# A change to a kernel

A Trainium2 kernel in raw Bass. Each change is traced through the code before it is run; then its result is given, and at the end why.

## The inputs

From the reference program:

~~~python
kernel_name = 'mk_vit_tower_cls_d1_tok_img768_r4_6aee12'
~~~

The reference program's inputs, by name, type and shape:

~~~text
x: float32 [64, 3, 224, 224]
cls_tok: float32 [1, 1, 192]
L0_tok_ln1_g: float32 [768]
L0_tok_ln1_b: float32 [768]
L0_tok_W_proj: float32 [768, 192]
L0_tok_b_proj: float32 [192]
L0_tok_ln2_g: float32 [192]
L0_tok_ln2_b: float32 [192]
L0_tok_pos_embedding: float32 [1, 197, 192]
L0_tok_cls_token: float32 [1, 1, 192]
L0_attn_qkv_w: float32 [2304, 192]
L0_attn_proj_w: float32 [192, 768]
L0_attn_proj_b: float32 [192]
L0_attn_tab_kv: float32 [30, 64]
L0_attn_tab_kh: float32 [30, 64]
L0_attn_tab_vv: float32 [30, 64]
L0_attn_tab_vh: float32 [30, 64]
L0_ffn_w_fc_sh: float32 [192, 192]
L0_ffn_w_proj_sh: float32 [192, 192]
L0_ffn_w1: float32 [8, 192, 192]
L0_ffn_w2: float32 [8, 192, 192]
L0_ffn_router_w: float32 [8, 192]
L0_ffn_balance_bias: float32 [8]
~~~

## The kernel

This version passes the check below. Parts that the changes do not touch are left out, as marked.

~~~python
import numpy as np
import concourse.bass as bass
from concourse import mybir
from contextlib import ExitStack
fp32 = mybir.dt.float32
fp32r = mybir.dt.float32r
ALU = mybir.AluOpType
ACT = mybir.ActivationFunctionType
AX = mybir.AxisListType
B, CH, IMG, PATCH = 64, 3, 224, 16
SIDE = IMG // PATCH
NTOK = SIDE * SIDE + 2
DIM = 192
PDIM = PATCH * PATCH * CH
HEADS, HD = 12, 64
PAIRS = HEADS // 2
EXPERTS = 8
EPS = 1e-5
SCALE = HD ** -0.5
GB = 8
GROUPS = B // GB
GT = GB * NTOK
HALF = NTOK // 2
TILES = 2 * GB
PRIMED = 1
C0, C1 = 128, DIM - 128
class Steps:
    def __init__(self, eng, sem, base=0):
        self.eng, self.sem, self.base, self.n = eng, sem, base, 0
# ... lines 30 to 44 left out
    def sem(self, name):
        return self.ctx.enter_context(self.nc.semaphore(f"{self.stage}_{name}"))
def view(ap, dims, offset=0):
    return bass.AP(tensor=ap.tensor, offset=ap.offset + offset, ap=[list(ap.ap[0])] + [list(d) for d in dims])
# ... lines 49 to 53 left out
def tokens_stage(nc, x, cls_tok, ln1_g, ln1_b, w_proj, b_proj, ln2_g, ln2_b, pos, cls_token, hidden0):
    P = GB * SIDE
# ... lines 56 to 61 stand in the diff
        normed = m.sb("normed", [P, 2, PDIM])
# ... lines 63 to 67 left out
        g2, b2 = m.sb("g2", [P, DIM]), m.sb("b2", [P, DIM])
        posb = m.sb("posb", [P, SIDE, DIM])
        eps = m.sb("eps", [128, 1])
        stat1, mv1 = m.sb("stat1", [P, SIDE, CH, 6]), m.sb("mv1", [P, SIDE, 2])
# ... lines 72 to 74 left out
        rows = m.sb("rows", [P, 2, SIDE, DIM])
        cls = m.sb("cls", [B, 2, DIM])
        clsp = m.sb("clsp", [B, DIM])
        ident = m.sb("ident", [128, 128])
# ... lines 79 to 84 stand in the diff
        dve_step, pool_step, passed = m.sem("dve_step"), m.sem("pool_step"), m.sem("passed")
# ... lines 86 to 89 left out
        rows_normed, rows_made = m.sem("rows_normed"), m.sem("rows_made")
        rows_out = [m.sem(f"rows_out{s}") for s in range(2)]
        b1x_made, cls_made, cls_out, posb_made = m.sem("b1x_made"), m.sem("cls_made"), m.sem("cls_out"), m.sem("posb_made")
        x_rows = x.rearrange("b c (r p) w -> c r b (p w)", p=PATCH)
        hid_rows = hidden0[:, 2:NTOK, :].rearrange("b (r w) d -> r b (w d)", w=SIDE)
        WEIGHTS, CONSTS = 4, 2 + 1 + 3
        with nc.Block() as block:
            @block.sync
            def _(sp):
                for s in (*rows_out, turned, patchT_made, y_made, rows_normed):
                    sp.sem_inc(s, PRIMED)
# ... lines 101 to 107 stand in the diff
                for g in range(SLOTS):
                    load(g)
                for g in range(GROUPS):
# ... lines 111 to 119 stand in the diff
                def deviation1(n):
# ... lines 121 to 149 left out
            def _(pool):
# ... lines 151 to 163 left out
                nc.gpsimd.tensor_tensor(cls[:, 1, :], cls[:, 1, :], clsp[:, :], ALU.add).then_inc(cls_made, 1)
                nc.gpsimd.tensor_tensor(posb[:, :, :], posb[:, :, :],
                                        view(b2[:, :], [[0, SIDE], [1, DIM]]), ALU.add).then_inc(posb_made, 1)
# ... lines 167 to 181 stand in the diff
                nc.vector.memset(eps[:, :], EPS).then_inc(eps_made, 1)
                dve.wait_ge(weights_in, 16 * WEIGHTS)
# ... lines 184 to 186 left out
                def statistics1(s, wv):
                    px = view(pixels[:, s, 0, :], [[IMG, CH * PATCH], [1, PATCH]], wv * PATCH)
                    for c in range(CH):
                        ins = nc.vector.bn_stats(stat1[:, wv, c, :], view(pixels[:, s, c, :], [[IMG, PATCH], [1, PATCH]], wv * PATCH))
                    return ins
# ... lines 192 to 196 left out
                def scale_shift1(st, n):
                    dve.wait_ge(sd1_made, n)
                    st.did(nc.vector.reciprocal(rstd1[:, :, :], rstd1[:, :, :]))
                    st.settle()
# ... lines 201 to 209 stand in the diff
                nc.vector.tensor_tensor(bias[:, :], y_bank[0][0:P, 0:DIM], bias[:, :], ALU.add)
# ... lines 211 to 216 left out
                for g in range(GROUPS):
# ... lines 218 to 224 stand in the diff
                        if wv:
# ... lines 226 to 244 left out
                    if g >= 2:
                        dve.wait_ge(rows_out[s], 16 * (g // 2) + PRIMED)
# ... lines 247 to 254 stand in the diff
                pe.wait_ge(b1x_made, 1)
# ... lines 256 to 288 left out
def attention_stage(nc, hidden0, qkv_w, proj_w, proj_b, tab_kv, tab_kh, tab_vv, tab_vh, hidden1):
    ROWS = 30
    EXT = 32
    WIDE = 72
    NG = 30
    CLSG = 15
    HC = 396
    UNIT = TILES
    STEPS = PAIRS * UNIT
    TURN, FIRST, LAST = 8, 16, 16
    VALUES = GB
    STATS, DEVIATION = 40, 72
    RING = 4
    with ExitStack() as ctx:
        m = Memory(nc, ctx, "att")
        xres = m.sb("xres", [HALF, 2, TILES, DIM])
        norm = m.sb("norm", [HALF, 4, DIM])
        x0h, x0l, x1 = (m.sb(n, [128, GT], fp32r) for n in ("x0h", "x0l", "x1"))
        w0h, w0l, w1h, w1l = (m.sb(n, [128, 3, PAIRS, 128], fp32r) for n in ("w0h", "w0l", "w1h", "w1l"))
        pw = m.sb("pw", [128, PAIRS, DIM])
        pbias = m.sb("pbias", [HALF, DIM])
        q2 = m.sb("q2", [128, GT])
        qx, kx = m.sb("qx", [128, 2, 2, GT]), m.sb("kx", [128, 2, 2, GT])
        vx = m.sb("vx", [HALF, TILES, 2, 160])
        oT = m.sb("oT", [128, 2, GT])
        rx = m.sb("rx", [96, 2, GT])
        tq = m.sb("tq", [128, NG, WIDE])
        tv = m.sb("tv", [96, NG, 128])
        tabT = m.sb("tabT", [128, 2, ROWS])
        onehot = m.sb("onehot", [EXT, 1 + 15 * SIDE])
        rowhot = view(norm[0:EXT, 0, :], [[1, 1 + 15 * SIDE]])
        ident = m.sb("ident", [128, 128])
# ... lines 321 to 325 left out
        p_bank = [m.bank(f"p{i}") for i in range(RING)]
        s_bank = [m.bank(f"s{i}") for i in range(2)]
# ... lines 328 to 339 stand in the diff
            m.sem("scores"), m.sem("peaks"), m.sem("exps"), m.sem("probs"), m.sem("turned"), m.sem("probT_made"),
            m.sem("outs"), m.sem("outs_used"))
        inverted = m.sem("inverted")
        hidden_out = m.sem("hidden_out")
        h0_tiles = hidden0.rearrange("b (h p) d -> p (b h) d", p=HALF)
        h1_tiles = hidden1.rearrange("b (h p) d -> p (b h) d", p=HALF)
        QROWS = 3 * HEADS * HD
# ... lines 347 to 363 left out
                    [(14 - r, SIDE * (r - 12)) for r in range(12, 15)]]
# ... lines 365 to 371 stand in the diff
        raw_lo, raw_hi = (QROWS // 128 - RAW) * DIM, (QROWS // 128 - RAW) * DIM + HEADS * HD
        raw_p0, raw_p1 = q2[:, raw_lo:raw_hi], rx[0:C1, 0, 0:HEADS * HD]
        def first_jobs(p):
# ... lines 375 to 380 stand in the diff
        COST = {"turn": [10] * TURN, "first": [9] * 8 + [8, 8, 8, 5] + [8, 8, 8, 4] + [10] * VALUES,
# ... lines 382 to 419 left out
        before = {"first": "opening", "middle": "middle", "last": "middle"}
# ... lines 421 to 436 left out
        with nc.Block() as block:
            @block.sync
# ... lines 439 to 446 stand in the diff
                        sp.dma_start(tv[half + p:half + p + n, a:a + na, 64 * head:64 * head + 64],
# ... lines 448 to 454 left out
                    rows_of(16, 14, 0, 1, tab_vh, 15, 0)
# ... lines 456 to 461 stand in the diff
                            sp.wait_ge(free[bank], through(base_of(g + 1, v), v, "last", -1, LAST - 1, bank) + PRIMED)
                        else:
                            sp.wait_ge(free[bank], through(base_of(g, "last"), "last", "last", PAIRS - 1, LAST - 1, bank) + PRIMED)
                    sp.dma_start(h1_tiles[:, bass.ds(g * TILES, TILES), :], xres[:, s, :, :]).then_inc(hidden_out, 16)
# ... lines 466 to 475 left out
            def _(pool):
# ... lines 477 to 492 left out
                for half in range(2):
                    for i, tab in enumerate((tab_kv, tab_kh)):
                        with nc.allow_non_contiguous_dma(reason="a small table, transposed"):
# ... lines 496 to 504 stand in the diff
                        pool.wait_ge(inverted, g * STEPS + i + 1)
                        nc.gpsimd.tensor_tensor(prob[:, i % 2, :, :], prob[:, i % 2, :, :],
                                                view(total[:, i % 2, :], [[1, 2], [0, NTOK]]), ALU.mult).then_inc(probs, 1)
# ... lines 508 to 513 left out
                with pool.Fori(0, GROUPS // 2) as pair:
                    for s in range(2):
# ... lines 516 to 537 stand in the diff
                    k, s = order[v][kind, p, j], p % 2
                    if kind == "last" or (kind == "first" and 12 <= j < 16):
                        return
                    bank = p_bank[k % RING]
                    act.wait_ge(full[k % RING], base + k // RING + 1)
                    if kind == "turn":
                        cols = slice(j * NTOK, (j + 1) * NTOK)
                        nc.scalar.activation(x0h[:, cols], bank[:, 0:NTOK], ACT.Copy)
                        nc.scalar.activation(x1[0:C1, cols], bank[0:C1, NTOK:2 * NTOK], ACT.Copy).then_inc(high_made, 1)
                        return
                    elif j < 4:
                        cols = slice(j * HC, (j + 1) * HC)
                        nc.scalar.activation(view(q2[:, :], [[1, HC // NTOK], [GB, NTOK]], j * HC // NTOK),
                                             bank[:, 0:HC].rearrange("p (b n) -> p b n", n=NTOK), ACT.Copy, scale=SCALE)
                        nc.scalar.activation(qx[0:64, s, 0, cols], bank[0:64, 0:HC], ACT.Copy, scale=SCALE)
                        ins = nc.scalar.activation(qx[64:128, s, 1, cols], bank[64:128, 0:HC], ACT.Copy, scale=SCALE)
                    elif j < 8:
                        cols = slice((j - 4) * HC, (j - 3) * HC)
                        nc.scalar.activation(kx[0:64, s, 0, cols], bank[0:64, 0:HC], ACT.Copy)
                        ins = nc.scalar.activation(kx[64:128, s, 1, cols], bank[64:128, 0:HC], ACT.Copy)
                    elif j < 12:
                        first, n = ROWSPAN[j - 8]
                        for src, lo, head in ((32, 64, 0), (0, 32, 1)):
                            ins = nc.scalar.activation(view(qx[lo:lo + 32, s, head, :], [[NTOK, GB], [1, n]], first),
                                                       by_image(bank[src:src + 32, :], n), ACT.Copy)
                    else:
                        b = j - FIRST
                        if v != "opening":
                            act.wait_ge(outs, g * STEPS + (p - 1) * UNIT + 2 * b + 2)
                        ins = nc.scalar.activation(
                            view(vx[:, 2 * b:2 * b + 2, :, :], [[160, 4], [96, 2], [1, HD]]),
                            view(bank[0:HALF, :], [[128, 4], [HD, 2], [1, HD]]), ACT.Copy)
                    ins.then_inc(free[k % RING], 1)
# ... lines 571 to 575 left out
                def group(g, s, v):
                    base = base_of(g, v)
                    for i in range(STEPS):
# ... lines 579 to 589 left out
                        for j in spreads[v][i]:
                            job(base, g, v, *j)
# ... lines 592 to 601 stand in the diff
                    turned_out((GROUPS - 1) * STEPS + i, i)
# ... lines 603 to 609 stand in the diff
                dve.wait_ge(hid_in[0], 16)
# ... lines 611 to 613 left out
                st.settle_apart(passed)
# ... lines 615 to 655 stand in the diff
                                                      ALU.subtract, ALU.mult)
# ... lines 657 to 663 left out
                def job(base, g, gs, v, kind, p, j):
# ... lines 665 to 703 left out
                    elif kind == "last":
# ... lines 705 to 710 left out
                        dst = xres[:, gs if p >= 0 else 1 - gs, 2 * (j - 8):2 * (j - 7), :]
                        ins = nc.vector.tensor_tensor(dst, bank[0:HALF, 0:2 * DIM].rearrange("p (t d) -> p t d", t=2),
                                                      dst, ALU.add)
                    else:
# ... lines 715 to 723 stand in the diff
                    nc.vector.tensor_copy(view(rx[ext:ext + 32, p % 2, :], [[GB, NTOK]], b), o_bank[ext:ext + 32, 0:NTOK]
                                          ).then_inc(outs_used, 1)
# ... lines 726 to 729 left out
                def group(g, s, v):
                    st = Steps(dve, dve_step, STARTED + g * PER_GROUP)
                    base = base_of(g, v)
                    for i in range(STEPS):
                        n = g * STEPS + i
# ... lines 735 to 744 stand in the diff
                            if STATS <= i < STATS + TILES:
# ... lines 746 to 755 left out
                                    ins.then_inc(mv_made, 1)
# ... lines 757 to 782 stand in the diff
                    else:
                        cols = slice(128 * t, 128 * t + 128)
# ... lines 785 to 798 stand in the diff
                def job(base, g, v, kind, p, j):
# ... lines 800 to 870 left out
                def weigh(n, i, base, v):
                    j = i - 3
                    p, b, head = j % STEPS // UNIT, j % UNIT // 2, j % 2
                    M, v0 = (128, 32) if head else (96, 0)
                    if j >= 0 and p % 2 == 0 and head == 0:
                        k = order[v]["first", p, FIRST + b]
                        pe.wait_ge(free[k % RING], through(base, v, "first", p, FIRST + b, k % RING) + PRIMED)
                    pe.wait_ge(probT_made, n - 3 + 1)
                    if not isinstance(n, int) or n >= 4:
                        pe.wait_ge(outs_used, n - 3)
                    for k in range(2):
                        ins = nc.tensor.matmul(o_bank[0:M, 0:NTOK], vx[:, 2 * b + k, p % 2, v0:v0 + M],
                                               probT[:, j % 2, k * NTOK:(k + 1) * NTOK],
                                               start=(k == 0), stop=(k == 1))
                    ins.then_inc(outs, 1)
                def group(g, s, v):
                    base = base_of(g, v)
                    for i in range(STEPS):
# ... lines 889 to 895 left out
                        for h in range(2):
                            q0 = b * NTOK + h * HALF
                            ins = nc.tensor.matmul(s_bank[i % 2][0:HALF, h * NTOK:(h + 1) * NTOK],
                                                   qx[0:K, p % 2, head, q0:q0 + HALF],
                                                   kx[0:K, p % 2, head, b * NTOK:(b + 1) * NTOK], start=True, stop=True)
# ... lines 901 to 911 stand in the diff
                    n = (GROUPS - 1) * STEPS + i
# ... lines 913 to 917 left out
def experts_stage(nc, hidden1, w_fc_sh, w_proj_sh, w1, w2, router_w, balance_bias, out):
    TB = 3
    BT = TB * 128
    BLOCKS = B * NTOK // BT
    MLPS = EXPERTS + 1
    HID = MLPS * DIM
    HT = (HID + 127) // 128
    with ExitStack() as ctx:
# ... lines 926 to 931 left out
        raw0, raw1 = m.sb("raw0", [C0, HID + EXPERTS]), m.sb("raw1", [C1, HID + EXPERTS])
        w0h, w0l = m.sb("w0h", [C0, HID + EXPERTS], fp32r), m.sb("w0l", [C0, HID + EXPERTS], fp32r)
        w1h, w1l = m.sb("w1h", [128, HID + EXPERTS], fp32r), m.sb("w1l", [128, HID + EXPERTS], fp32r)
# ... lines 935 to 941 left out
        ident = m.sb("ident", [128, 128])
# ... lines 943 to 945 left out
        expo, sc, sb_, eq, first, left, second, weight, gate = (m.sb(n, [128, TB, EXPERTS]) for n in (
            "expo", "score", "biased", "eq", "first", "left", "second", "weight", "gate"))
        top = m.sb("top", [128, TB, 1])
        t_bank = [m.bank(f"t{i}") for i in range(2)]
# ... lines 950 to 952 left out
        w_in, router_in, w_made, ranks_made, hid_in = m.sem("w_in"), m.sem("router_in"), m.sem("w_made"), m.sem("ranks_made"), [m.sem(f"hid_in{i}") for i in range(2)]
# ... lines 954 to 956 left out
# ... lines 957 to 962 stand in the diff
        down_cleared, odds_cleared = m.sem("down_cleared"), m.sem("odds_cleared")
        gate_rows = nc.dram_tensor("gate_rows", [2, EXPERTS, BT], fp32, kind="Internal").ap()
        h_tiles = hidden1.rearrange("b n d -> (b n) d").rearrange("(t p) d -> p t d", p=128)
        o_tiles = out.rearrange("b n d -> (b n) d").rearrange("(t p) d -> p t d", p=128)
        CHUNKS = [12, 13] + list(range(12))
        SHARED = 2
# ... lines 969 to 975 stand in the diff
                for s in acc_out:
                    sp.sem_inc(s, PRIMED)
# ... lines 978 to 982 left out
                def store(it, s):
                    sp.wait_ge(summed, it * TB + 2 * TB)
                    sp.dma_start(o_tiles[:, bass.ds(it * TB, TB), :], acc[:, s, :, :]).then_inc(acc_out[s], 16)
                def spread_gates(k, s):
# ... lines 987 to 989 left out
                    for h in range(2):
                        half = EXPERTS // 2
                        src = gate_rows[s, half * h:half * (h + 1), :]
                        sp.dma_start(gates[:, s, half * h:half * (h + 1), :],
# ... lines 994 to 1006 stand in the diff
                sp.wait_ge(down_cleared, 2)
                sp.dma_start(down[0:64, 13, :], w_proj_sh[128:DIM, :]).then_inc(w_in, 16)
# ... lines 1009 to 1050 left out
            def _(act):
# ... lines 1052 to 1058 left out
                def relu_of(k, s, n):
# ... lines 1060 to 1068 left out
                    if CHUNKS[n] == 13:
                        act.wait_ge(relu_made, k * HT + n + 1)
                        nc.scalar.activation(odds[0:EXPERTS, :], odds[0:EXPERTS, :], ACT.Exp, scale=-1.0).then_inc(expo_made, 1)
                def turned_gates(k):
                    act.wait_ge(gate_turned, k + 1)
# ... lines 1074 to 1082 stand in the diff
                turned_gates(0)
# ... lines 1084 to 1097 left out
            def _(dve):
# ... lines 1099 to 1117 left out
                def low(k, s):
                    dve.wait_ge(high_made, k + 1)
                    nc.vector.tensor_tensor(x0l[:, s, :], t_bank[0][:, 0:BT], x0h[:, s, :].bitcast(fp32), ALU.subtract)
                    nc.vector.tensor_tensor(x1[C1:128, s, :], t_bank[1][0:C1, 0:BT], x1[0:C1, s, :].bitcast(fp32), ALU.subtract
                                            ).then_inc(xT_made, 1)
# ... lines 1123 to 1164 left out
                def sums(it, pair, s):
                    dve.wait_ge(acc_in[s], pair * 16 + 16)
                    for t in range(TB):
                        dve.wait_ge(down_done, it * TB + t + 1)
                        nc.vector.tensor_tensor(acc[:, s, t, :], y_bank[t][:, 0:DIM], acc[:, s, t, :], ALU.add).then_inc(summed, 1)
                dve.wait_ge(hid_in[0], 16)
# ... lines 1171 to 1188 stand in the diff
                statistics(1, first_steps)
# ... lines 1190 to 1217 left out
            def _(pe):
# ... lines 1219 to 1254 left out
                def down_(it, s, n):
# ... lines 1256 to 1260 left out
                    for t in range(TB):
# ... lines 1262 to 1265 left out
                        if n == HT - 1:
# ... lines 1267 to 1274 stand in the diff
                turn_gates(0)
# ... lines 1276 to 1292 left out
def vit_tower(nc, x, cls_tok, ln1_g, ln1_b, w_proj, b_proj, ln2_g, ln2_b, pos, cls_token, qkv_w, proj_w, proj_b,
              tab_kv, tab_kh, tab_vv, tab_vh, w_fc_sh, w_proj_sh, w1, w2, router_w, balance_bias, out):
    hidden0 = nc.dram_tensor("hidden0", [B, NTOK, DIM], fp32, kind="Internal").ap()
# ... lines 1296 to 1316 left out
~~~

## The check

Each version is built for the chip and then run in the instruction-level simulator with its race detector on. The run must end, and the outputs must be finite and agree with the reference within bounds. A version can fail by a data race, a semaphore race, a deadlock, NaN or inf, wrong values, a read of memory that it has not written, or a refusal by the build. The simulator fills memory that was never written with NaN and refuses most reads of bytes that still belong to an earlier tile.

## Change 1, to the kernel above

~~~diff
--- before.py
+++ after.py
@@ -56,6 +56,7 @@
     KC = PDIM // 128
     XROW = PATCH * IMG
     SLOTS = 3
+    POOLED = 6
     with ExitStack() as ctx:
         m = Memory(nc, ctx, "tok")
         pixels = m.sb("pixels", [P, SLOTS, CH, XROW])
@@ -79,6 +80,8 @@
         t_bank = [[m.bank(f"t{v}{i}") for i in range(2)] for v in range(2)]
         y_bank = [m.bank(f"y{v}") for v in range(2)]
         pixels_in = [m.sem(f"pixels_in{s}") for s in range(SLOTS)]
+        channel_in = [m.sem(f"channel_in{c}") for c in range(CH)]
+        last_normed, last_scaled, last_made = m.sem("last_normed"), m.sem("last_scaled"), m.sem("last_made")
         consts_in, weights_in, ident_made = m.sem("consts_in"), m.sem("weights_in"), m.sem("ident_made")
         eps_made = m.sem("eps_made")
         bias_full, w_scaled = m.sem("bias_full"), m.sem("w_scaled")
@@ -101,7 +104,7 @@
                 def load(g):
                     for c in range(CH):
                         sp.dma_start(pixels[:, g % SLOTS, c, :], x_rows[c, :, g * GB:(g + 1) * GB, :]
-                                     ).then_inc(pixels_in[g % SLOTS], 16)
+                                     ).then_inc(pixels_in[g % SLOTS] if g else channel_in[c], 16)
                 def store(g, s):
                     sp.wait_ge(rows_made, g + 1)
                     sp.dma_start(hid_rows[:, g * GB:(g + 1) * GB, :], rows[:, s, :, :]).then_inc(rows_out[s], 16)
@@ -111,9 +114,14 @@
                     if g + SLOTS < GROUPS:
                         sp.wait_ge(normed_made, (g + 1) * SIDE)
                         load(g + SLOTS)
-                    store(g, g % 2)
+                    if g + 1 < GROUPS:
+                        store(g, g % 2)
+                last, s = GROUPS - 1, (GROUPS - 1) % 2
+                for made, count, lo, hi in ((rows_made, GROUPS, 0, POOLED), (last_made, 1, POOLED, SIDE)):
+                    sp.wait_ge(made, count)
+                    sp.dma_start(hid_rows[:, last * GB:(last + 1) * GB, lo * DIM:hi * DIM], rows[:, s, lo:hi, :]).then_inc(rows_out[s], 16)
                 for s in range(2):
-                    sp.wait_ge(rows_out[s], 16 * (GROUPS // 2) + PRIMED)
+                    sp.wait_ge(rows_out[s], 16 * (GROUPS // 2 + s) + PRIMED)
             @block.scalar
             def _(act):
                 act.wait_ge(eps_made, 1)
@@ -167,15 +175,13 @@
                 pool.wait_ge(cls_made, 1)
                 pool.dma_start(hidden0[:, 0:2, :], cls[:, :, :]).then_inc(cls_out, 16)
                 pool.wait_ge(posb_made, 1)
-                with pool.Fori(0, GROUPS // 2) as pair:
-                    gg = pair * 2
-                    for s in range(2):
-                        g = gg + s
-                        pool.wait_ge(rows_normed, g + 1 + PRIMED)
-                        nc.gpsimd.tensor_tensor(rows[:, s, :, :], rows[:, s, :, :], view(g2[:, :], [[0, SIDE], [1, DIM]]), ALU.mult
-                                                ).then_inc(pool_step, 1)
-                        pool.wait_ge(pool_step, g + 1)
-                        nc.gpsimd.tensor_tensor(rows[:, s, :, :], rows[:, s, :, :], posb[:, :, :], ALU.add).then_inc(rows_made, 1)
+                for g in range(GROUPS):
+                    s, n = g % 2, SIDE if g + 1 < GROUPS else POOLED
+                    pool.wait_ge(rows_normed, g + 1 + PRIMED)
+                    nc.gpsimd.tensor_tensor(rows[:, s, 0:n, :], rows[:, s, 0:n, :], view(g2[:, :], [[0, n], [1, DIM]]), ALU.mult
+                                            ).then_inc(pool_step, 1)
+                    pool.wait_ge(pool_step, g + 1)
+                    nc.gpsimd.tensor_tensor(rows[:, s, 0:n, :], rows[:, s, 0:n, :], posb[:, 0:n, :], ALU.add).then_inc(rows_made, 1)
                 pool.wait_ge(cls_out, 16)
             @block.vector
             def _(dve):
@@ -201,9 +207,10 @@
                     nc.vector.scalar_tensor_tensor(shift1[:, :, :], mv1[:, :, 0:1], -1.0, rstd1[:, :, :], ALU.mult, ALU.mult
                                                    ).then_inc(shift1_made, 1)
                 st = Steps(dve, dve_step, 0)
-                dve.wait_ge(pixels_in[0], 16 * CH)
-                for wv in range(SIDE):
-                    ins = statistics1(0, wv)
+                for c in range(CH):
+                    dve.wait_ge(channel_in[c], 16)
+                    for wv in range(SIDE):
+                        ins = nc.vector.bn_stats(stat1[:, wv, c, :], view(pixels[:, 0, c, :], [[IMG, PATCH], [1, PATCH]], wv * PATCH))
                 st.did(ins)
                 aggregate(st, mv1, stat1, mv1_made)
                 dve.wait_ge(bias_full, 1)
@@ -218,7 +225,8 @@
                     s, more = g % 2, g + 1 < GROUPS
                     st = Steps(dve, dve_step, 2 + g * PER_GROUP)
                     if more:
-                        dve.wait_ge(pixels_in[(g + 1) % SLOTS], 16 * CH * ((g + 1) // SLOTS + 1))
+                        loads = (g + 1) // SLOTS + (1 if (g + 1) % SLOTS else 0)
+                        dve.wait_ge(pixels_in[(g + 1) % SLOTS], 16 * CH * loads)
                     dve.wait_ge(rows_normed, g + PRIMED)
                     for wv in range(SIDE + 1):
                         t = g * SIDE + wv - 1
@@ -247,8 +255,18 @@
                     for wv in range(SIDE):
                         ins = nc.vector.tensor_scalar(rows[:, s, wv, :], y[:, wv, :], mv2[:, wv, 0:1], rstd2[:, wv, :],
                                                       ALU.subtract, ALU.mult)
-                        if wv == SIDE - 1:
+                        if wv == (SIDE if more else POOLED) - 1:
                             ins.then_inc(rows_normed, 1)
+                    if not more:
+                        ins.then_inc(last_normed, 1)
+                        dve.wait_ge(last_normed, 1)
+                        rest = SIDE - POOLED
+                        nc.vector.tensor_tensor(rows[:, s, POOLED:, :], rows[:, s, POOLED:, :], view(g2[:, :], [[0, rest], [1, DIM]]),
+                                                ALU.mult).then_inc(last_scaled, 1)
+                        dve.wait_ge(last_scaled, 1)
+                        dve.wait_ge(posb_made, 1)
+                        nc.vector.tensor_tensor(rows[:, s, POOLED:, :], rows[:, s, POOLED:, :], posb[:, POOLED:, :], ALU.add
+                                                ).then_inc(last_made, 1)
                     assert st.n == (PER_GROUP if more else PER_GROUP - 2), st.n
             @block.tensor
             def _(pe):
@@ -328,12 +346,14 @@
         t_bank, o_bank = m.bank("t"), m.bank("o")
         mv_made, sd_made = m.sem("mv_made"), m.sem("sd_made")
         consts_in, onehot_made, zeroed = m.sem("consts_in"), m.sem("onehot_made"), m.sem("zeroed")
-        tables_in, tables_made, raw_in = m.sem("tables_in"), m.sem("tables_made"), m.sem("raw_in")
+        tables_in, tables_made, raw_in = m.sem("tables_in"), m.sem("tables_made"), [m.sem(f"raw_in{i}") for i in range(3)]
         hid_in, resid_made = [m.sem(f"hid_in{i}") for i in range(2)], m.sem("resid_made")
         norm_made, dve_step, passed = m.sem("norm_made"), m.sem("dve_step"), m.sem("passed")
         full = [m.sem(f"full{i}") for i in range(RING)]
         free = [m.sem(f"free{i}") for i in range(RING)]
-        prep_full, prep_free = m.sem("prep_full"), [m.sem(f"prep_free{i}") for i in range(2)]
+        prep_bank = [*s_bank, t_bank, o_bank]
+        prep_full, prep_free = m.sem("prep_full"), [m.sem(f"prep_free{i}") for i in range(4)]
+        keys_made, keys_cleared = m.sem("keys_made"), m.sem("keys_cleared")
         prep_high, high_made, raw_used = m.sem("prep_high"), m.sem("high_made"), m.sem("raw_used")
         cleared = m.sem("cleared")
         scores, peaks, exps, probs, turned, probT_made, outs, outs_used = (
@@ -365,7 +385,7 @@
         ROWSPAN = [(0, 57), (57, 56), (113, 56), (169, 29)]
         COLBANKS = [range(0, 4), range(4, 8), range(8, 12), range(12, 14)]
         def prep_jobs():
-            return [("qkv", t) for t in range(QROWS // 128)] + [("proj", p) for p in range(PAIRS)]
+            return [("proj", p) for p in range(PAIRS)] + [("qkv", t) for t in [*range(RAW, QROWS // 128), *range(RAW)]]
         RAW = GT // DIM * 2
         raw_qkv = [view(oT[:, :, :], [[1, DIM]], t * DIM) for t in range(RAW)]
         raw_qkv += [q2[:, (t - RAW) * DIM:(t - RAW + 1) * DIM] for t in range(RAW, QROWS // 128)]
@@ -375,6 +395,7 @@
             return [("first", p, j) for j in range(FIRST + (VALUES if p % 2 == 0 else 0))]
         def last_jobs(p):
             return [("last", p, j) for j in range(LAST)]
+        EARLY = 8
         NEXT = PAIRS
         turns = [("turn", NEXT, j) for j in range(TURN)]
         opening = turns + first_jobs(NEXT)
@@ -439,8 +460,7 @@
             def _(sp):
                 for s in (hidden_out, *free):
                     sp.sem_inc(s, PRIMED)
-                for g in range(2):
-                    sp.dma_start(xres[:, g, :, :], h0_tiles[:, g * TILES:(g + 1) * TILES, :]).then_inc(hid_in[g], 16)
+                sp.dma_start(xres[:, 0, :, :], h0_tiles[:, 0:TILES, :]).then_inc(hid_in[0], 16)
                 sp.wait_ge(cleared, 1)
                 for half, head in ((64, 0), (32, 1)):
                     def rows_of(p, n, a, na, tab, first, astep):
@@ -456,6 +476,7 @@
                     rows_of(30, 1, 0, 1, tab_vh, 0, 0)
                     rows_of(16, 14, 16, 14, tab_vh, 2, 1)
                     rows_of(30, 1, 16, 14, tab_vh, 0, 0)
+                sp.dma_start(xres[:, 1, :, :], h0_tiles[:, TILES:2 * TILES, :]).then_inc(hid_in[1], 16)
                 def store(g, s, v):
                     for bank in range(RING):
                         if v:
@@ -496,9 +517,17 @@
                             pool.dma_start(tabT[64 * half:64 * half + 64, i, :], tab.rearrange("r d -> d r")).then_inc(consts_in, 16)
                 pool.dma_start(pbias[:, :], bass.AP(tensor=proj_b.tensor, offset=proj_b.offset, ap=[[0, HALF], [1, DIM]])
                                ).then_inc(consts_in, 16)
+                nc.gpsimd.memset(kx[:], 0.0).then_inc(keys_cleared, 1)
                 nc.gpsimd.memset(qx[:], 0.0)
-                pool.wait_ge(prep_full, len(prep_jobs()))
+                pool.wait_ge(prep_full, PAIRS)
                 nc.gpsimd.memset(rx[:], 0.0).then_inc(zeroed, 1)
+                pool.wait_ge(zeroed, 1)
+                pool.wait_ge(keys_cleared, 1)
+                for s in range(2):
+                    for lo, head in ((64, 0), (32, 1)):
+                        pool.wait_ge(keys_made, 2 * s + head)
+                        nc.gpsimd.tensor_copy(view(kx[lo:lo + 32, s, head, :], [[NTOK, GB], [1, NTOK]]),
+                                              view(onehot[:, :], [[0, GB], [1, NTOK]])).then_inc(keys_made, 1)
                 pool.wait_ge(consts_in, 16 * 5)
                 def group(g, s):
                     for i in range(STEPS):
@@ -516,22 +545,27 @@
                         group(pair * 2 + s, s)
             @block.scalar
             def _(act):
-                for src, dst in ((qkv_w[0:128 * RAW, :].rearrange("(t p) c -> p t c", p=128),
-                                  view(oT[:, :, :], [[DIM, RAW], [1, DIM]])),
-                                 (qkv_w[128 * RAW:QROWS, :].rearrange("(t p) c -> p t c", p=128),
-                                  view(q2[:, :], [[DIM, QROWS // 128 - RAW], [1, DIM]])),
-                                 (proj_w[0:128, :], raw_p0), (proj_w[128:DIM, :], raw_p1)):
-                    act.dma_start(dst, src).then_inc(raw_in, 16)
-                for n, (kind, t) in enumerate(prep_jobs()):
+                first = RAW // 2
+                for src, dst, arrived in (
+                        (proj_w[0:128, :], raw_p0, raw_in[0]), (proj_w[128:DIM, :], raw_p1, raw_in[0]),
+                        (qkv_w[128 * RAW:QROWS, :].rearrange("(t p) c -> p t c", p=128),
+                         view(q2[:, :], [[DIM, QROWS // 128 - RAW], [1, DIM]]), raw_in[0]),
+                        (qkv_w[0:128 * first, :].rearrange("(t p) c -> p t c", p=128),
+                         view(oT[:, :, :], [[DIM, first], [1, DIM]]), raw_in[1]),
+                        (qkv_w[128 * first:128 * RAW, :].rearrange("(t p) c -> p t c", p=128),
+                         view(oT[:, :, :], [[DIM, RAW - first], [1, DIM]], first * DIM), raw_in[2])):
+                    act.dma_start(dst, src).then_inc(arrived, 16)
+                def prep(n):
+                    kind, t = prep_jobs()[n]
                     act.wait_ge(prep_full, n + 1)
-                    bank, at = p_bank[n % 2], (t // 6, t % 6)
+                    bank, at = prep_bank[n % 4], (t // 6, t % 6)
                     if kind == "qkv":
                         nc.scalar.activation(w0h[:, *at, :], bank[:, 0:128], ACT.Copy)
                         for lo in (0, C1):
                             ins = nc.scalar.activation(w1h[lo:lo + C1, *at, :], bank[0:C1, 128:256], ACT.Copy)
                         ins.then_inc(prep_high, 1)
                     else:
-                        nc.scalar.activation(pw[:, t, 0:DIM], bank[:, 0:DIM], ACT.Copy).then_inc(prep_free[n % 2], 1)
+                        nc.scalar.activation(pw[:, t, 0:DIM], bank[:, 0:DIM], ACT.Copy).then_inc(prep_free[n % 4], 1)
                 def deviation():
                     nc.scalar.activation(sd[:, :, :], mv[:, :, 1:2], ACT.Sqrt, bias=eps[0:HALF, :]).then_inc(sd_made, 1)
                 def job(base, g, v, kind, p, j):
@@ -592,10 +626,16 @@
                         if i == DEVIATION and v != "last":
                             act.wait_ge(mv_made, g + 2)
                             deviation()
-                act.wait_ge(tables_made, 1)
+                for n in range(EARLY):
+                    prep(n)
                 act.wait_ge(mv_made, 1)
                 deviation()
-                for j in opening:
+                for j in range(TURN):
+                    job(0, 0, "opening", *opening[j])
+                    for n in (EARLY + 2 * j, EARLY + 2 * j + 1):
+                        prep(n)
+                act.wait_ge(keys_made, 4)
+                for j in opening[TURN:]:
                     job(0, 0, "opening", *j)
                 groups(act, group)
                 for i in range(STEPS, STEPS + 2):
@@ -603,7 +643,7 @@
             @block.vector
             def _(dve):
                 nc.vector.memset(eps[:, :], EPS)
-                for t in (tv, tq, kx):
+                for t in (tv, tq):
                     nc.vector.memset(t[:], 0.0).then_inc(cleared, 1)
                 PER_GROUP = TILES + 1
                 st = Steps(dve, dve_step, 0)
@@ -615,41 +655,17 @@
                 for t in range(TILES):
                     ins = nc.vector.bn_aggr(mv[:, t, :], stat[:, t, :])
                 ins.then_inc(mv_made, 1)
-                dve.wait_ge(consts_in, 16 * 5)
-                dve.wait_ge(cleared, 3)
-                for lo, at in ((0, 32), (64, 0)):
-                    src = tabT[lo:lo + 64, :, :]
-                    def table(a, na, col, n, which, first, cstep, astep):
-                        nc.vector.tensor_copy(tq[lo:lo + 64, a:a + na, at + col:at + col + n],
-                                              view(src, [[astep, na], [cstep, n]], which * ROWS + first))
-                    table(0, 15, 0, 15, 0, 1, 1, 1)
-                    table(0, 15, 15, 1, 0, 0, 0, 0)
-                    table(CLSG, 1, 0, 16, 0, 0, 0, 0)
-                    table(CLSG, 1, 16, 15, 1, 0, 0, 0)
-                    table(0, 1, 16, 14, 1, 15, 1, 0)
-                    table(0, 1, 30, 1, 1, 0, 0, 0)
-                    table(16, 14, 16, 14, 1, 2, 1, 1)
-                    table(16, 14, 30, 1, 1, 0, 0, 0)
-                dve.wait_ge(onehot_made, 9)
-                for s in range(2):
-                    for lo, head in ((64, 0), (32, 1)):
-                        ins = nc.vector.tensor_copy(view(kx[lo:lo + 32, s, head, :], [[NTOK, GB], [1, NTOK]]),
-                                                    view(onehot[:, :], [[0, GB], [1, NTOK]]))
-                ins.then_inc(tables_made, 1)
-                for n in range(QROWS // 128):
-                    dve.wait_ge(prep_high, n + 1)
-                    bank, at = p_bank[n % 2], (n // 6, n % 6)
+                def prep(n):
+                    kind, t = prep_jobs()[n]
+                    if kind != "qkv":
+                        return
+                    dve.wait_ge(prep_high, n - PAIRS + 1)
+                    bank, at = prep_bank[n % 4], (t // 6, t % 6)
                     nc.vector.tensor_tensor(w0l[:, *at, :], bank[:, 0:128], w0h[:, *at, :].bitcast(fp32), ALU.subtract)
                     for lo in (0, C1):
                         ins = nc.vector.tensor_tensor(w1l[lo:lo + C1, *at, :], bank[0:C1, 128:256],
                                                       w1h[0:C1, *at, :].bitcast(fp32), ALU.subtract)
-                    ins.then_inc(prep_free[n % 2], 1)
-                for h in range(2):
-                    dve.wait_ge(prep_full, 1 + h + len(prep_jobs()))
-                    for s in range(2):
-                        ins = nc.vector.tensor_copy(view(vx[:, h:h + 1, s, 64:96], [[4 * 160, GB], [1, EXT]]),
-                                                    view(s_bank[h][0:HALF, 0:EXT], [[0, GB], [1, EXT]]))
-                ins.then_inc(tables_made, 1)
+                    ins.then_inc(prep_free[n % 4], 1)
                 def normalise(s, j):
                     for t in (2 * j, 2 * j + 1):
                         ins = nc.vector.tensor_scalar(norm[:, t % 4, :], xres[:, s, t, :], mv[:, t, 0:1], sd[:, t, :],
@@ -715,9 +731,9 @@
                         return
                     ins.then_inc(free[k % RING], 1)
                 def put_out(n, i):
-                    j = i - 4
+                    j = i - 3
                     p, b, head = j % STEPS // UNIT, j % UNIT // 2, j % 2
-                    dve.wait_ge(outs, n - 4 + 1)
+                    dve.wait_ge(outs, n - 3 + 1)
                     cols = slice(b * NTOK, (b + 1) * NTOK)
                     lo, ext = (64, 32) if head else (0, 64)
                     nc.vector.tensor_copy(oT[lo:lo + 64, p % 2, cols], o_bank[lo:lo + 64, 0:NTOK])
@@ -735,10 +751,10 @@
                         dve.wait_ge(scores, n + 1)
                         nc.vector.tensor_reduce(npeak[:, i % 2, :], s_bank[i % 2][0:HALF, 0:2 * NTOK].rearrange(
                             "p (h k) -> p h k", h=2), AX.X, ALU.max, negate=True).then_inc(peaks, 1)
-                        if v != "first" or i >= 4:
-                            put_out(n, i)
                         if v != "first" or i >= 1:
                             inverted_sums(n, i)
+                        if v != "first" or i >= 3:
+                            put_out(n, i)
                         for j in spreads[v][i]:
                             job(base, g, s, v, *j)
                         if v != "last":
@@ -757,26 +773,58 @@
                             elif i == DEVIATION + 2:
                                 begin_turns(g + 1, 1 - s, st)
                     return st
+                for n in range(EARLY):
+                    prep(n)
+                dve.wait_ge(onehot_made, 9)
                 begin_turns(0, 0, st)
                 STARTED = st.n
-                for j in opening:
+                for j in range(TURN):
+                    job(0, -1, 1, "opening", *opening[j])
+                    for n in (EARLY + 2 * j, EARLY + 2 * j + 1):
+                        prep(n)
+                dve.wait_ge(consts_in, 16 * 5)
+                dve.wait_ge(cleared, 2)
+                for lo, at in ((0, 32), (64, 0)):
+                    src = tabT[lo:lo + 64, :, :]
+                    def table(a, na, col, n, which, first, cstep, astep):
+                        nc.vector.tensor_copy(tq[lo:lo + 64, a:a + na, at + col:at + col + n],
+                                              view(src, [[astep, na], [cstep, n]], which * ROWS + first))
+                    table(0, 15, 0, 15, 0, 1, 1, 1)
+                    table(0, 15, 15, 1, 0, 0, 0, 0)
+                    table(CLSG, 1, 0, 16, 0, 0, 0, 0)
+                    table(CLSG, 1, 16, 15, 1, 0, 0, 0)
+                    table(0, 1, 16, 14, 1, 15, 1, 0)
+                    table(0, 1, 30, 1, 1, 0, 0, 0)
+                    table(16, 14, 16, 14, 1, 2, 1, 1)
+                    table(16, 14, 30, 1, 1, 0, 0, 0)
+                for h in range(2):
+                    dve.wait_ge(prep_full, 1 + h + len(prep_jobs()))
+                    for s in range(2):
+                        ins = nc.vector.tensor_copy(view(vx[:, h:h + 1, s, 64:96], [[4 * 160, GB], [1, EXT]]),
+                                                    view(s_bank[h][0:HALF, 0:EXT], [[0, GB], [1, EXT]]))
+                ins.then_inc(tables_made, 1)
+                for j in opening[TURN:]:
                     job(0, -1, 1, "opening", *j)
                 groups(dve, group)
-                for i in range(STEPS, STEPS + 4):
+                for i in range(STEPS, STEPS + 3):
                     n = (GROUPS - 1) * STEPS + i
-                    put_out(n, i)
                     if i == STEPS:
                         inverted_sums(n, i)
+                    put_out(n, i)
                 for j in closing:
                     job(base_of(GROUPS - 1, "last"), GROUPS - 1, 1, "last", *j)
             @block.tensor
             def _(pe):
-                pe.wait_ge(onehot_made, 9)
-                pe.wait_ge(raw_in, 16 * 4)
-                for n, (kind, t) in enumerate(prep_jobs()):
-                    if n >= 2:
-                        pe.wait_ge(prep_free[n % 2], n // 2)
-                    bank = p_bank[n % 2]
+                pe.wait_ge(onehot_made, 2)
+                def prep(n):
+                    kind, t = prep_jobs()[n]
+                    if n == 0:
+                        pe.wait_ge(raw_in[0], 48)
+                    elif kind == "qkv" and t in (0, RAW // 2):
+                        pe.wait_ge(raw_in[2 if t else 1], 16)
+                    if n >= 4:
+                        pe.wait_ge(prep_free[n % 4], n // 4)
+                    bank = prep_bank[n % 4]
                     if kind == "qkv":
                         nc.tensor.transpose(bank[:, 0:128], raw_qkv[t][:, 0:C0], ident[:, :])
                         ins = nc.tensor.transpose(bank[0:C1, 128:256], raw_qkv[t][:, C0:DIM], ident[:, :])
@@ -785,14 +833,13 @@
                         nc.tensor.transpose(bank[:, 0:128], raw_p0[:, cols], ident[:, :])
                         ins = nc.tensor.transpose(bank[:, 128:DIM], raw_p1[:, cols], ident[0:C1, 0:C1])
                     ins.then_inc(prep_full, 1)
-                for h in range(2):
-                    nc.tensor.transpose(s_bank[h][0:HALF, 0:EXT], onehot[:, h * HALF:(h + 1) * HALF], ident[0:EXT, 0:EXT]
-                                        ).then_inc(prep_full, 1)
-                for b in range(2):
-                    pe.wait_ge(prep_free[b], len(prep_jobs()) // 2)
-                pe.wait_ge(tables_made, 2)
-                pe.wait_ge(zeroed, 1)
-                pe.wait_ge(tables_in, 16 * 16)
+                def spread_onehot():
+                    pe.wait_ge(onehot_made, 9)
+                    for b in range(4):
+                        pe.wait_ge(prep_free[b], len(prep_jobs()) // 4)
+                    for h in range(2):
+                        nc.tensor.transpose(s_bank[h][0:HALF, 0:EXT], onehot[:, h * HALF:(h + 1) * HALF], ident[0:EXT, 0:EXT]
+                                            ).then_inc(prep_full, 1)
                 def all_read(base, v, kind, p, j, banks=range(RING)):
                     for b in banks:
                         pe.wait_ge(free[b], through(base, v, kind, p, j, b) + PRIMED)
@@ -901,11 +948,22 @@
                         ins.then_inc(scores, 1)
                         if v != "first" or i >= 2:
                             turn_probs(n, i)
+                        if v != "first" or i >= 3:
+                            weigh(n, i, base, v)
                         for j in spreads[v][i]:
                             job(base, g, v, *j)
-                        if v != "first" or i >= 3:
-                            weigh(n, i, base, v)
-                for j in opening:
+                for n in range(EARLY):
+                    prep(n)
+                for j in range(TURN):
+                    job(0, -1, "opening", *opening[j])
+                    for n in (EARLY + 2 * j, EARLY + 2 * j + 1):
+                        prep(n)
+                spread_onehot()
+                pe.wait_ge(tables_made, 1)
+                pe.wait_ge(keys_made, 4)
+                pe.wait_ge(zeroed, 1)
+                pe.wait_ge(tables_in, 16 * 16)
+                for j in opening[TURN:]:
                     job(0, -1, "opening", *j)
                 groups(pe, group)
                 for i in range(STEPS, STEPS + 3):
@@ -957,6 +1015,7 @@
         up_done, relu_made, squared, gated = m.sem("up_done"), m.sem("relu_made"), m.sem("squared"), m.sem("gated")
         gate_made, gate_turned, gateT_made, gate_stored = (m.sem("gate_made"), m.sem("gate_turned"), m.sem("gateT_made"),
                                                            m.sem("gate_stored"))
+        piece_in, piece_high, piece_low = [m.sem(f"piece_in{i}") for i in range(EXPERTS // 2 + 1)], m.sem("piece_high"), m.sem("piece_low")
         gates_in = [[m.sem(f"gates_in{i}{h}") for h in range(2)] for i in range(2)]
         down_done, summed, acc_out = m.sem("down_done"), m.sem("summed"), [m.sem(f"acc_out{i}") for i in range(2)]
         acc_in = [m.sem(f"acc_in{i}") for i in range(2)]
@@ -969,7 +1028,8 @@
         GATED = HT - SHARED
         ROUTE, PARTS, GATES, STATS, NORM, TURNS = 3, range(4, 8), 10, 8, 10, 12
         AHEAD = 3
-        WEIGHTS = 8
+        WEIGHTS = 4
+        PIECES = [(EXPERTS * DIM, HID + EXPERTS)] + [(2 * i * DIM, 2 * (i + 1) * DIM) for i in range(EXPERTS // 2)]
         with nc.Block() as block:
             @block.sync
             def _(sp):
@@ -994,13 +1054,13 @@
                                      bass.AP(tensor=src.tensor, offset=src.offset, ap=[[0, 128], [BT, half], [1, BT]])
                                      ).then_inc(gates_in[s][h], 16)
                 load(0, 0)
+                sp.dma_start(raw0[:, EXPERTS * DIM:HID], w_fc_sh[0:C0, :]).then_inc(piece_in[0], 16)
+                sp.dma_start(raw1[:, EXPERTS * DIM:HID], w_fc_sh[C0:DIM, :]).then_inc(piece_in[0], 16)
+                for i in range(EXPERTS // 2):
+                    for dst, lo, hi in ((raw0, 0, C0), (raw1, C0, DIM)):
+                        sp.dma_start(dst[:, 2 * i * DIM:2 * (i + 1) * DIM].rearrange("c (e h) -> c e h", e=2),
+                                     w1[2 * i:2 * i + 2, lo:hi, :].rearrange("e c h -> c e h")).then_inc(piece_in[1 + i], 16)
                 load(1, 1)
-                sp.dma_start(raw0[:, 0:EXPERTS * DIM].rearrange("c (e h) -> c e h", e=EXPERTS),
-                             w1[:, 0:C0, :].rearrange("e c h -> c e h")).then_inc(w_in, 16)
-                sp.dma_start(raw1[:, 0:EXPERTS * DIM].rearrange("c (e h) -> c e h", e=EXPERTS),
-                             w1[:, C0:DIM, :].rearrange("e c h -> c e h")).then_inc(w_in, 16)
-                sp.dma_start(raw0[:, EXPERTS * DIM:HID], w_fc_sh[0:C0, :]).then_inc(w_in, 16)
-                sp.dma_start(raw1[:, EXPERTS * DIM:HID], w_fc_sh[C0:DIM, :]).then_inc(w_in, 16)
                 sp.dma_start(down[:, 0:12, :], w2.rearrange("e h d -> (e h) d").rearrange("(j q) d -> q j d", q=128)
                              ).then_inc(w_in, 16)
                 sp.dma_start(down[:, 12, :], w_proj_sh[0:128, :]).then_inc(w_in, 16)
@@ -1074,9 +1134,20 @@
                     if not isinstance(k, int):
                         act.wait_ge(gate_stored, k * 16)
                     nc.scalar.activation(gateT[:, :], r_bank[0:EXPERTS, 0:BT], ACT.Copy).then_inc(gateT_made, 1)
+                def weights_high(i):
+                    lo, hi = PIECES[i]
+                    act.wait_ge(piece_in[i], 32)
+                    if i == 0:
+                        act.wait_ge(router_in, 32)
+                    nc.scalar.activation(w0h[:, lo:hi], raw0[:, lo:hi], ACT.Copy)
+                    for at in (0, C1):
+                        ins = nc.scalar.activation(w1h[at:at + C1, lo:hi], raw1[:, lo:hi], ACT.Copy)
+                    ins.then_inc(piece_high, 1)
                 act.wait_ge(w_made, 1)
                 deviation(0)
                 high(0, 0)
+                for i in range(len(PIECES)):
+                    weights_high(i)
                 act.wait_ge(odds_cleared, 1)
                 for n in range(HT):
                     relu_of(0, 0, n)
@@ -1171,18 +1242,14 @@
                 first_steps = Steps(dve, dve_step, 0)
                 statistics(0, first_steps)
                 layernorm(0, 0, first_steps)
+                low(0, 0)
+                for i, (lo, hi) in enumerate(PIECES):
+                    dve.wait_ge(piece_high, i + 1)
+                    nc.vector.tensor_tensor(w0l[:, lo:hi], raw0[:, lo:hi], w0h[:, lo:hi].bitcast(fp32), ALU.subtract)
+                    for at in (0, C1):
+                        ins = nc.vector.tensor_tensor(w1l[at:at + C1, lo:hi], raw1[:, lo:hi], w1h[0:C1, lo:hi].bitcast(fp32), ALU.subtract)
+                    ins.then_inc(piece_low, 1)
                 dve.wait_ge(w_in, 16 * WEIGHTS)
-                dve.wait_ge(router_in, 32)
-                nc.vector.tensor_copy(w0h[:, :], raw0[:, :])
-                for lo in (0, C1):
-                    ins = nc.vector.tensor_copy(w1h[lo:lo + C1, :], raw1[:, :])
-                ins.then_inc(w_made, 1)
-                dve.wait_ge(w_made, 2)
-                nc.vector.tensor_tensor(w0l[:, :], raw0[:, :], w0h[:, :].bitcast(fp32), ALU.subtract)
-                for lo in (0, C1):
-                    ins = nc.vector.tensor_tensor(w1l[lo:lo + C1, :], raw1[:, :], w1h[0:C1, :].bitcast(fp32), ALU.subtract)
-                ins.then_inc(w_made, 1)
-                low(0, 0)
                 dve.wait_ge(ranks_made, 3)
                 route(0, first_steps, range(4))
                 dve.wait_ge(hid_in[1], 16)
@@ -1267,8 +1334,9 @@
                             ins.then_inc(down_done, 1)
                 pe.wait_ge(ranks_made, 2)
                 turn(0)
-                pe.wait_ge(w_made, 3)
                 for n in range(HT):
+                    if n == 0 or (n >= SHARED and CHUNKS[n] % 3 == 0):
+                        pe.wait_ge(piece_low, 1 if n == 0 else 2 + CHUNKS[n] // 3)
                     up(0, 0, n)
                     if n == ROUTE:
                         route(0)
~~~

### Trace

1. Hunks in order.
- Tokens: `POOLED = 6`; `channel_in`, `last_normed`, `last_scaled`, `last_made`. Group 0's loads signal per channel. The last store is split in two. The Pool loop is unrolled. DVE finishes columns 6 to 13 of the last group.
- Attention set-up: `raw_in` is three semaphores; prep moves from `p_bank` to `[*s_bank, t_bank, o_bank]`; projection jobs come first; `EARLY = 8`; `kx` clearing and keys move to Pool; `xres` slot 1 loads later; prep interleaves with turns.
- Attention steady state: `put_out` lags 3 instead of 4 and follows `inverted_sums`; `weigh` precedes the jobs.
- Experts: weights arrive and split in five `PIECES`; ACT makes the high parts; `WEIGHTS` goes from 8 to 4; PE waits on `piece_low`.

2. Do the pixel counts hold? Group 0 signals `channel_in[c]` once each, and DVE waits 16 on each. For `g + 1` = 1, `loads` = 0+1; for 3 it is 1+0 (slot 0's first counted load is group 3); for 4 it is 2; for 6 it is 2; for 7 it is 3. Each equals the loads so far on that semaphore, with 48 per load. The last `bn_stats` (c=2, wv=13) carries `st.did`.

3. Last rows, g=7, s=1. DVE increments `rows_normed` at wv=5; the wait `g + 1 + PRIMED` = 9 admits Pool to `rows[:, 1, 0:6, :]`. DVE keeps writing columns 6 to 13, which are disjoint. wv=13 increments `last_normed`, a different instruction from wv=5, so no second increment is attached. The scale waits for it, and the add waits for `last_scaled` and `posb_made`.

4. DVE reads `g2` before its `posb_made` wait. Is the load ordered? At g=7 DVE passed `rows_out[1]` at 16·3+1, which follows group 5's store, which follows `rows_made` from Pool's own use of `g2`. That chain closes it. The two final DMAs add 32: `rows_out[1]` = 1+48+32 = 81 = 16·(4+1)+1; `rows_out[0]` = 65. Full totals are awaited. Column slices 0:1152 and 1152:2688 match 6 and 8 columns.

5. Prep numbers. GT=1584, RAW=16, QROWS/128=18, so 24 jobs: proj 0 to 5, then qkv 16, 17, 0 to 15. `raw_in[0]` gets three DMAs, 48, and covers proj plus q2's tiles. PE waits `raw_in[1]` at t=0 and `raw_in[2]` at t=8; the DMAs carry tiles 0 to 7 and 8 to 15.

6. Prep bank reuse: n=4 waits `prep_free[0]` ≥ 1 (ACT, n=0); n=6 waits `prep_free[2]` ≥ 1 (ACT, n=2); n=10 waits 2 (DVE, n=6); n=23 waits `prep_free[3]` ≥ 5. `prep_high` for n=6 is 1. DVE reads a bank only after ACT's increment, so the two never meet in it. Before the onehot transposes PE waits 24/4 = 6 on all four.

7. Does the opening cycle? ACT's prep 0 to 7 needs only PE; PE's 4 to 7 need ACT. DVE gives `mv_made` before its prep 6 and 7. ACT's `deviation()` follows, then `begin_turns`. In the turn loop every engine takes turn j, then 8+2j and 9+2j, ending at 23. PE's n=12 at j=2 needs DVE's n=8 at j=0. No cycle appears.

8. Scratch overlap. `rowhot` lives in `norm`; DVE waits `onehot_made` 9 before `begin_turns`. `rx` holds `raw_p1`; Pool waits `prep_full` 6, the last proj transpose, before clearing it. `q2` is rewritten only after ACT's prep(23). `oT` is rewritten in `put_out`, far after.

9. PE now starts at `onehot_made` 2. Whether those two are `ident` lies in omitted lines; experts' `ranks_made, 2` before its first turn has the same form. This stays open.

10. Keys. Pool clears `kx` (`keys_cleared`), `qx`, then `rx` (`zeroed`), and waits both before copying. The GPSIMD page says consecutive Pool instructions are no barrier between cores; reading `onehot` after Pool wrote it needs, here, a wait on completion or an explicit drain. `zeroed` is raised by a later Pool instruction, complete only when all cores are done with it, and each core takes its share in order; earlier Pool onehot writes are therefore finished, if Pool made them. `keys_made` runs 0,1,2,3 and ends at 4. ACT and PE wait 4, so ACT's `kx` writes come after. For `qx`, ACT waits `full`, and PE waited `zeroed`.

11. Tables. `cleared` now totals 2; SP waits 1 (tv) and DVE waits 2. `tq` and the four `vx` copies precede the sole `tables_made` increment; PE waits 1. DVE's `consts_in` wait moved after the turns; `pbias` use is not printed in DVE's turn, and Pool keeps its own wait of 80.

12. The new step order. DVE step i waits `outs` ≥ n−2, raised by `weigh` in PE step i. That `weigh` needs `probT_made` n−2, from ACT step i−1, and `outs_used` n−3, from DVE step i−1. `turn_probs` in step i needs Pool's probs n−2, whose `inverted_sums` ran in DVE step i−1. PE's jobs follow `weigh`, so DVE's jobs after `put_out` do not block it. The tail runs i = 96 to 98 and puts out indices 93 to 95. Counts close.

13. Could `weigh` wait for a value job not yet issued? It waits for `FIRST + b`; a job placed in the same step would now come after. The ACT wait on `outs` for pair p−1 opens its window at (p−1)·16+2b+4, and use is at p·16+2b+3, a wide gap. The spreading lines are omitted, so nothing printed places one on the last step.

14. Experts. Piece 0 is 1536:1736, including the router's 8 columns; ACT waits `router_in` 32 there. Chunks 12 and 13 need `piece_low` 1; chunks 0, 3, 6, 9 wait 2, 3, 4, 5, with 384 columns per piece. Four `w_in` DMAs were removed, so 8 becomes 4. ACT's `w_made` 1 remains: the old code incremented twice here yet waited 3, so one earlier increment exists. The down weights were covered by `w_made` 3; now PE's `turn_gates(0)` follows DVE's route, after `w_in`.

15. ACT's weights need only DMAs, after `high(0, 0)`; DVE's `low(0, 0)` needs that `high`. Operands `raw1` and `w1h[0:C1]` both start at partition 0, so no quadrant mismatch arises.

16. No printed line gives a fault. The riskiest new access is `put_out` one step earlier, closed by `dve.wait_ge(outs, n - 3 + 1)` with `weigh` moved ahead of the jobs. Residual risk is the omitted spreading and ident lines. The forecast is a pass.

Verdict before the run: it passes the check (chance of passing: 75 in 100).

### Result

The version passed the check. It also gave the right result on a Trainium2 chip.

## Why change 1 passed

A near version failed with a data race:

~~~text
RaceCondition: Serialization hazard (Pool instruction with Q7 core 4 writing SBUF partitions 64-79 then Pool instruction with Q7 core 0 writing SBUF partitions 64-79): the earlier instruction is Pool instruction #54 and engine Pool is only synchronized with Pool instructions through #52 when the current instruction issues; two Q7 cores both reading, or both writing, the same 16 SBUF partitions at the same time can corrupt data and hang the Pool engine (seen on trn2 hardware). Make the Pool engine wait for the earlier instruction's completion before it issues the current one.
Earlier instruction:
[cut]
~~~

From that version to this one:

~~~diff
--- before.py
+++ after.py
@@ -522,10 +522,11 @@
                 pool.wait_ge(prep_full, PAIRS)
                 nc.gpsimd.memset(rx[:], 0.0).then_inc(zeroed, 1)
+                pool.wait_ge(zeroed, 1)
                 pool.wait_ge(keys_cleared, 1)
                 for s in range(2):
                     for lo, head in ((64, 0), (32, 1)):
-                        ins = nc.gpsimd.tensor_copy(view(kx[lo:lo + 32, s, head, :], [[NTOK, GB], [1, NTOK]]),
-                                                    view(onehot[:, :], [[0, GB], [1, NTOK]]))
-                ins.then_inc(keys_made, 1)
+                        pool.wait_ge(keys_made, 2 * s + head)
+                        nc.gpsimd.tensor_copy(view(kx[lo:lo + 32, s, head, :], [[NTOK, GB], [1, NTOK]]),
+                                              view(onehot[:, :], [[0, GB], [1, NTOK]])).then_inc(keys_made, 1)
                 pool.wait_ge(consts_in, 16 * 5)
                 def group(g, s):
@@ -634,5 +635,5 @@
                     for n in (EARLY + 2 * j, EARLY + 2 * j + 1):
                         prep(n)
-                act.wait_ge(keys_made, 1)
+                act.wait_ge(keys_made, 4)
                 for j in opening[TURN:]:
                     job(0, 0, "opening", *j)
@@ -960,5 +961,5 @@
                 spread_onehot()
                 pe.wait_ge(tables_made, 1)
-                pe.wait_ge(keys_made, 1)
+                pe.wait_ge(keys_made, 4)
                 pe.wait_ge(zeroed, 1)
                 pe.wait_ge(tables_in, 16 * 16)
~~~

The place that could most easily break is Pool's move from clearing to copying keys. The memsets of `kx`, `qx` and `rx` start at partition 0, so partitions 64-79 belong to core 4. The first key copy writes `kx[lo:lo + 32, s, head, :]` with `lo` 64; its cores are counted from partition 64, so core 0 writes 64-79.

The deciding rule comes from the message: two Q7 cores must not write the same 16 partitions at the same time, and the hazard is real on trn2. The Trainium skill's GPSIMD page adds that consecutive Pool instructions are no barrier between cores.

The near version waited only on `keys_cleared`, raised by the first memset, and the message says Pool was synchronized only through #52 when #54 conflicted. The printed part of the message names no buffers; #54 is likely the `rx` memset and the later instruction the first key copy. `rx` and `kx` are different bytes, but the rule concerns partitions.

Here `pool.wait_ge(zeroed, 1)` makes Pool wait for the `rx` memset to complete on all cores. `pool.wait_ge(keys_made, 2 * s + head)` also orders the four copies one after another. No run with only one of these two edits is shown. The kernel before the change had DVE make the copies, so this Pool pair did not exist.

The trace in hindsight. The forecast was right. Step 10 was decisive: it found that Pool waits both `zeroed` and `keys_cleared` before copying, and that `zeroed` means all cores have finished the `rx` memset. It argued only from reads of `onehot`, though, and never noted that partitions 64-79 pass from core 4 to core 0. Step 16 named `put_out`, not this, as the riskiest access.

Step 9 (`onehot_made` 2), step 13 (spreading) and part of step 12 (`turn_probs`, `probT_made`) rested on left-out lines; the pass shows no failure there in the simulator, and the chip run gave the right result.

To carry over. When work moves to Pool with an operand starting at another partition, map each Q7 core to its partitions from that start, and check for a completion wait on, or an explicit drain after, the last earlier Pool instruction in which a different core touches them in the same way (both reading, or both writing), even in another buffer.
